# Per-tile scratch for the layer-norm stage of layers 1 to 3 on the Vector engine

A Trainium2 kernel in raw Bass, reviewed for correctness before it was run.

## The reference

~~~python
import numpy as np
import jax
import jax.numpy as jnp
def _softmax(x, axis=-1):
    return jax.nn.softmax(x, axis=axis)
def _gelu(x):
    return jax.nn.gelu(x, approximate=True)
def _silu(x):
    return jax.nn.silu(x)
def _sigmoid(x):
    return jax.nn.sigmoid(x)
def _layernorm(x, axis=-1, eps=1e-05):
    m = jnp.mean(x, axis=axis, keepdims=True)
    v = jnp.var(x, axis=axis, keepdims=True)
    return (x - m) / jnp.sqrt(v + eps)
def _scatter_add(tgt, idx, src, axis=0):
    return tgt.at[idx].add(src)
def _segment_sum(src, seg, n):
    return jax.ops.segment_sum(src, seg, n)
kernel_name = 'mk_adj_resnorm_d4_adj_r2_e7fe7d'
def setup_inputs(seed: int=0):
    np.random.seed(seed)
    _w = jnp.asarray
    def _rec_inputs():
        import jax
        import jax.numpy as jnp
        _gk = jax.random.key(seed)
        x = -0.0005963 + 1.001 * jax.random.normal(jax.random.fold_in(_gk, 1), (2048, 256), jnp.float32)
        _a = jax.random.bernoulli(jax.random.fold_in(_gk, 2), 0.000976562, (2048, 2048))
        _a = jnp.logical_or(_a, jnp.swapaxes(_a, -1, -2))
        _a = jnp.logical_or(_a, jnp.eye(2048, dtype=bool))
        _af = _a.astype(jnp.float32)
        adj = _af
        return (x, adj)
    x, adj = _rec_inputs()
    def _L0_gnn_setup():
        import jax, jax.numpy as jnp
        import numpy as np
        N = 3072
        D_IN = 256
        D_OUT = 256
        DENSITY = 0.005
        key = jax.random.key(seed)
        ks = jax.random.split(key, 12)
        x = jax.random.normal(ks[0], (N, D_IN), dtype=jnp.float32)
        adj_a = (jax.random.uniform(ks[1], (N, N)) < DENSITY).astype(jnp.float32)
        adj_b = (jax.random.uniform(ks[2], (N, N)) < DENSITY).astype(jnp.float32)
        W_sa = jax.random.normal(ks[3], (D_IN, D_OUT), dtype=jnp.float32) * (1.414 / np.sqrt(D_IN + D_OUT))
        a_sa = jax.random.normal(ks[4], (1, 2 * D_OUT), dtype=jnp.float32) * (1.414 / np.sqrt(1 + 2 * D_OUT))
        stdv = 1.0 / np.sqrt(D_OUT)
        W_gcnb = jax.random.uniform(ks[5], (D_IN, D_OUT), minval=-stdv, maxval=stdv, dtype=jnp.float32)
        b_gcnb = jax.random.uniform(ks[6], (D_OUT,), minval=-stdv, maxval=stdv, dtype=jnp.float32)
        s = 1.0 / np.sqrt(2 * D_IN)
        Wa = jax.random.uniform(ks[7], (1, 2 * D_IN), minval=-s, maxval=s, dtype=jnp.float32)
        ba = jax.random.uniform(ks[8], (1,), minval=-s, maxval=s, dtype=jnp.float32)
        Wb = jax.random.uniform(ks[9], (1, 2 * D_IN), minval=-s, maxval=s, dtype=jnp.float32)
        bb = jax.random.uniform(ks[10], (1,), minval=-s, maxval=s, dtype=jnp.float32)
        return {'x': x, 'adj_a': adj_a, 'adj_b': adj_b, 'W_sa': W_sa, 'a_sa': a_sa, 'W_gcnb': W_gcnb, 'b_gcnb': b_gcnb, 'Wa': Wa, 'ba': ba, 'Wb': Wb, 'bb': bb}
    _L0_gnn_all = _L0_gnn_setup()
    _L0_gnn_in = {k: v for k, v in _L0_gnn_all.items() if k in ('W_sa', 'a_sa', 'W_gcnb', 'b_gcnb', 'Wa', 'ba', 'Wb', 'bb')}
    del _L0_gnn_all
    def _L1_gnn_setup():
        import jax, jax.numpy as jnp
        import numpy as np
        N = 4096
        D_IN = 256
        HEADS = 8
        DPH = 256 // HEADS
        EDGE_P = 0.01
        key = jax.random.key(seed)
        k1, k2, k3 = jax.random.split(key, 3)
        H = jax.random.normal(k1, (N, D_IN), dtype=jnp.float32)
        adj = (jax.random.uniform(k2, (N, N)) < EDGE_P).astype(jnp.float32)
        limit = float(np.sqrt(6.0 / (D_IN + DPH)))
        W = jax.random.uniform(k3, (HEADS, D_IN, DPH), jnp.float32, -limit, limit)
        b = jnp.zeros((HEADS, DPH), jnp.float32)
        return {'H': H, 'adj': adj, 'W': W, 'b': b}
    _L1_gnn_all = _L1_gnn_setup()
    _L1_gnn_in = {k: v for k, v in _L1_gnn_all.items() if k in ('W', 'b')}
    del _L1_gnn_all
    def _L2_gnn_setup():
        import jax, jax.numpy as jnp
        import numpy as np
        N = 4096
        IN_F = 256
        OUT_F = 256
        key = jax.random.key(seed)
        k1, k2, k3, k4 = jax.random.split(key, 4)
        input = jax.random.normal(k1, (N, IN_F), dtype=jnp.float32)
        adj = jax.random.uniform(k2, (N, N), dtype=jnp.float32)
        W = jax.random.normal(k3, (OUT_F, IN_F), dtype=jnp.float32) / np.sqrt(IN_F)
        b = jax.random.normal(k4, (OUT_F,), dtype=jnp.float32) * 0.01
        return {'input': input, 'adj': adj, 'W': W, 'b': b}
    _L2_gnn_all = _L2_gnn_setup()
    _L2_gnn_in = {k: v for k, v in _L2_gnn_all.items() if k in ('W', 'b')}
    del _L2_gnn_all
    def _L3_gnn_setup():
        import jax, jax.numpy as jnp
        import numpy as np
        EPS = 1e-08
        key = jax.random.key(seed)
        k1, k2, k3, k4 = jax.random.split(key, 4)
        N, IN, OUT = (4096, 256, 256)
        x = jax.random.normal(k1, (N, IN), dtype=jnp.float32)
        adj = jax.random.uniform(k2, (N, N), dtype=jnp.float32)
        W = jax.random.normal(k3, (OUT, IN), dtype=jnp.float32) * (1.0 / np.sqrt(IN))
        b = jax.random.normal(k4, (OUT,), dtype=jnp.float32) * 0.01
        return {'x': x, 'adj': adj, 'W': W, 'b': b}
    _L3_gnn_all = _L3_gnn_setup()
    _L3_gnn_in = {k: v for k, v in _L3_gnn_all.items() if k in ('W', 'b')}
    del _L3_gnn_all
    return {'x': x, 'adj': adj, 'L0_gnn_W_sa': _L0_gnn_in['W_sa'], 'L0_gnn_a_sa': _L0_gnn_in['a_sa'], 'L0_gnn_W_gcnb': _L0_gnn_in['W_gcnb'], 'L0_gnn_b_gcnb': _L0_gnn_in['b_gcnb'], 'L0_gnn_Wa': _L0_gnn_in['Wa'], 'L0_gnn_ba': _L0_gnn_in['ba'], 'L0_gnn_Wb': _L0_gnn_in['Wb'], 'L0_gnn_bb': _L0_gnn_in['bb'], 'L1_gnn_W': _L1_gnn_in['W'], 'L1_gnn_b': _L1_gnn_in['b'], 'L2_gnn_W': _L2_gnn_in['W'], 'L2_gnn_b': _L2_gnn_in['b'], 'L3_gnn_W': _L3_gnn_in['W'], 'L3_gnn_b': _L3_gnn_in['b']}
def reference(x, adj, L0_gnn_W_sa, L0_gnn_a_sa, L0_gnn_W_gcnb, L0_gnn_b_gcnb, L0_gnn_Wa, L0_gnn_ba, L0_gnn_Wb, L0_gnn_bb, L1_gnn_W, L1_gnn_b, L2_gnn_W, L2_gnn_b, L3_gnn_W, L3_gnn_b):
    import jax
    import jax.numpy as jnp
    def _L0_gnn_ref(x, adj_a, adj_b, W_sa, a_sa, W_gcnb, b_gcnb, Wa, ba, Wb, bb):
        import jax, jax.numpy as jnp
        import numpy as np
        N = 3072
        D_IN = 256
        D_OUT = 256
        DENSITY = 0.005
        type_sum_a = adj_a @ x
        type_sum_b = adj_b @ x
        attn_a = jax.nn.sigmoid(jnp.concatenate([type_sum_a, x], axis=1) @ Wa.T + ba)
        attn_b = jax.nn.sigmoid(jnp.concatenate([type_sum_b, x], axis=1) @ Wb.T + bb)
        h = x @ W_sa
        Hd = h.shape[1]
        s_left = h @ a_sa[0, :Hd]
        s_right = h @ a_sa[0, Hd:]
        scores = s_left[:, None] + s_right[None, :]
        e = jnp.where(adj_a != 0, jnp.exp(-jax.nn.leaky_relu(scores, 0.01)), 0.0)
        attn = e / (jnp.sum(e, axis=1, keepdims=True) + 1e-05)
        x_a = attn @ h
        x_b = adj_b @ (x @ W_gcnb) + b_gcnb
        return jax.nn.sigmoid(attn_a * x_a + attn_b * x_b)
    def _L1_gnn_ref(H, adj, W, b):
        import jax, jax.numpy as jnp
        import numpy as np
        N = 4096
        D_IN = 256
        HEADS = 8
        DPH = 256 // HEADS
        EDGE_P = 0.01
        H_ = jnp.einsum('nd,hde->hne', H, W)
        out = jnp.einsum('nm,hme->hne', adj, H_) + b[:, None, :]
        return jnp.transpose(out, (1, 0, 2)).reshape(H.shape[0], HEADS * DPH)
    def _L2_gnn_ref(input, adj, W, b):
        import jax, jax.numpy as jnp
        import numpy as np
        N = 4096
        IN_F = 256
        OUT_F = 256
        h = jnp.einsum('ni,oi->no', input, W) + b
        return adj @ h
    def _L3_gnn_ref(x, adj, W, b):
        import jax, jax.numpy as jnp
        import numpy as np
        EPS = 1e-08
        deg = adj.sum(axis=1)
        dis = (deg + EPS) ** (-0.5)
        a_norm = dis[:, None] * adj * dis[None, :]
        h = a_norm @ x
        return h @ W.T + b
    x = _layernorm(x + _L0_gnn_ref(x, adj, adj, L0_gnn_W_sa, L0_gnn_a_sa, L0_gnn_W_gcnb, L0_gnn_b_gcnb, L0_gnn_Wa, L0_gnn_ba, L0_gnn_Wb, L0_gnn_bb), axis=-1)
    x = _layernorm(x + _L1_gnn_ref(x, adj, L1_gnn_W, L1_gnn_b), axis=-1)
    x = _layernorm(x + _L2_gnn_ref(x, adj, L2_gnn_W, L2_gnn_b), axis=-1)
    x = _layernorm(x + _L3_gnn_ref(x, adj, L3_gnn_W, L3_gnn_b), axis=-1)
    return x
_drawn_inputs = setup_inputs
def setup_inputs(seed=0):
    import zlib
    import numpy as np
    out = dict(_drawn_inputs(seed))
    spreads = {'L1_gnn_b': (0.0, 0.1)}
    factors = {'L0_gnn_b_gcnb': 4.246, 'L2_gnn_b': 4.111, 'L3_gnn_b': 8.0}
    for name, (base, spread) in spreads.items():
        noise = np.random.default_rng([zlib.crc32(name.encode()), seed]).standard_normal(out[name].shape)
        drawn = base * np.exp(spread * noise) if base else spread * noise
        out[name] = jnp.asarray(drawn.astype(out[name].dtype))
    for name, factor in factors.items():
        out[name] = (out[name] * factor).astype(out[name].dtype)
    return out
~~~

## The kernel before

This version failed with a data race:

~~~text
RaceCondition: Single-core race (core 0)
WRITE(v) without proper synchronization with prior op READ(v) which is DVE instruction #578, but this WRITE is only synchronized with DVE instructions through #577.
Prior Instruction I-1983 : DVE TensorScalarPtr wait:S[rs_ready]>=R[DVE_tmp_1980] out=[dt.float32@x32_set:R[DVE_tmp_1938][[4096, 128], [1, 256]]] in=[dt.float32@v_set:[[512, 128], [1, 256]], dt.float32@mv_set:[[8, 128], [1, 1]], dt.float32@rs_set:[[4, 128], [1, 1]]] op0=AluOpType.subtract reverse0=False op1=AluOpType.mult reverse1=False apply_transpose=False is_tensor_scalar_addr=False is_scalar_tensor_tensor=False is_tensor_tensor_scan=False negate_second_output=False  update:S[xn_ready]++1
Current Instruction I-1989 : DVE TensorScalarPtr out=[dt.float32@v_set:[[512, 128], [1, 256]]] in=[dt.float32@ps_set+3072:[[4096, 128], [1, 256]], dt.float32@scale_set:R[DVE_tmp_1994][[48, 128], [1, 1]], dt.float32@x32_set:R[DVE_tmp_2002][[4096, 128], [1, 256]]] op0=AluOpType.mult reverse0=False op1=AluOpType.add reverse1=False apply_transpose=False is_tensor_scalar_addr=False is_scalar_tensor_tensor=True is_tensor_tensor_scan=False negate_second_output=False 
~~~

~~~python
from contextlib import ExitStack
import concourse.bass as bass
from concourse import mybir
F32 = mybir.dt.float32
F16 = mybir.dt.float16
ALU = mybir.AluOpType
ACT = mybir.ActivationFunctionType
P = 128
CI = 512
LN_EPS = 1e-5
DEN_EPS = 1e-5
DEG_EPS = 1e-8
SLOPE = 0.01
def build(nc, x, adj, W_sa, a_sa, W_gcnb, b_gcnb, Wa, ba, Wb, bb, W1, b1, W2, b2, W3, b3, out):
    N, D = x.shape
    T = N // P
    K = D // P
    C = N // CI
    TC = CI // P
    Q = T // TC
    HEADS, _, DPH = W1.shape
    LAYERS = 3
    STEPS = LAYERS * C
    HI, LO = 0, 1
    U, ONE, V = D, D + 2, D + 2
    GW = D + 4
    with ExitStack() as ctx:
        def sb(name, shape, dt=F32):
            return ctx.enter_context(nc.sbuf_tensor(name, shape, dt))
        def sem(name):
            return ctx.enter_context(nc.semaphore(name))
        adjT = sb("adjT", [P, C, T, CI], F16)
        rows = sb("rows", [P, TC * N])
        adj_in = rows[:, :].rearrange("p (s n) -> p s n", s=TC)
        xs = rows[:, :].bitcast(F16).rearrange("p (l h t d) -> p l h t d", l=2, h=2, t=T)
        x_in = sb("x_in", [P, TC, D])
        y = x_in
        xT = sb("xT", [P, K, TC, P])
        x32 = sb("x32", [P, T, D])
        h1 = sb("h1", [P, T, D + 2])
        gs = sb("gs", [P, 2, T, GW], F16)
        sl = sb("sl", [P, 2, N])
        YT = sl[:, 0, 0:K * CI].rearrange("p (k n) -> p k n", k=K)
        lr = sb("lr", [P, TC, CI])
        er = sb("er", [P, TC, CI])
        w_raw = lr[:, 0:2, :].rearrange("p l (k n) -> p l k n", k=K)
        a_bc = er[:, 0, :]
        products = er[:, 1:3, :].rearrange("p a (k d) -> p (a k) d", d=D)
        wH = sb("wH", [P, K, D + 1])
        wG = sb("wG", [P, K, GW])
        wL = sb("wL", [P, LAYERS, K, D])
        wl = sb("wl", [P, K])
        wl_rep = sb("wl_rep", [P, K, P])
        bias = sb("bias", [P, 1 + LAYERS, D])
        bab = sb("bab", [P, 2])
        ident = sb("ident", [P, P])
        srs = sb("srs", [P, 2, T])
        vab = sb("vab", [P, T, 2])
        scale = sb("scale", [P, LAYERS, T])
        bscale = sb("bscale", [P, LAYERS, T])
        btmp = sb("btmp", [P, D])
        ab = sb("ab", [P, TC, 2])
        rd = sb("rd", [P, TC])
        v = sb("v", [P, 2, D])
        st = sb("st", [P, TC, 6])
        mv = sb("mv", [P, TC, 2])
        rs = sb("rs", [P, TC])
        half = sb("half", [P, D])
        minus_half = sb("minus_half", [P, T])
        ps = ctx.enter_context(nc.psum_tensor("ps", [P, 8, CI], F32))
        H_BANK, G_BANK, X_BANK, S_BANK = 4, 5, 6, 7
        XA = TC
        Z_BANK = 4
        x_loaded = [sem(f"x_loaded{i}") for i in range(TC)]
        adj_loaded = [sem(f"adj_loaded{i}") for i in range(TC)]
        early_weights = sem("early_weights")
        late_weights = sem("late_weights")
        ident_ready = sem("ident_ready")
        tables_ready = sem("tables_ready")
        folded = sem("folded")
        w_transposed = sem("w_transposed")
        w_copied = sem("w_copied")
        x_transposed = sem("x_transposed")
        xT_copied = sem("xT_copied")
        x_kept = sem("x_kept")
        adj_transposed = sem("adj_transposed")
        act_copied = sem("act_copied")
        dve_copied = sem("dve_copied")
        hg_done = sem("hg_done")
        hg_copied = sem("hg_copied")
        g_split = sem("g_split")
        sl_done = sem("sl_done")
        sl_copied = sem("sl_copied")
        xb_done = sem("xb_done")
        xb_read = sem("xb_read")
        lr_ready = sem("lr_ready")
        exp_done = sem("exp_done")
        e_ready = sem("e_ready")
        e_used = sem("e_used")
        ab_ready = sem("ab_ready")
        ab_tanh = sem("ab_tanh")
        sum_ready = sem("sum_ready")
        sum_tanh = sem("sum_tanh")
        xn_ready = sem("xn_ready")
        hi_ready = sem("hi_ready")
        split_ready = sem("split_ready")
        var_ready = sem("var_ready")
        rs_ready = sem("rs_ready")
        dis_ready = sem("dis_ready")
        bias_temp = sem("bias_temp")
        bias_added = sem("bias_added")
        yt_done = sem("yt_done")
        yt_copied = sem("yt_copied")
        z_done = sem("z_done")
        dve_done = sem("dve_done")
        stored = sem("stored")
        x_t = x.rearrange("(t p) d -> t p d", p=P)
        adj_t = adj.rearrange("(t p) n -> t p n", p=P)
        out_c = out.rearrange("(c t p) d -> c p t d", p=P, t=TC)
        EARLY, LATE = 3 + 4 + 3, 2 + K + 3
        def split_step(s, layers=LAYERS):
            layer = s // C
            if not isinstance(layer, int):
                layer = layer.with_bounds(min_val=0, max_val=layers - 1)
            return layer, s % C
        def row(v1):
            return v1.rearrange("(a n) -> a n", a=1)
        block = ctx.enter_context(nc.Block())
        @block.sync
        def _(sp):
            def load(c, it):
                sp.dma_start(x_in[:, it, :], x_t[c * TC + it]).then_inc(x_loaded[it], 16)
            def load_adj(c, it):
                sp.dma_start(adj_in[:, it, :], adj_t[c * TC + it]).then_inc(adj_loaded[it], 16)
            for it in range(TC):
                load(0, it)
                load_adj(0, it)
            with sp.Fori(1, C) as c:
                for it in range(TC):
                    t = c * TC + it
                    sp.wait_ge(x_transposed, t - TC + 1)
                    sp.wait_ge(x_kept, t - TC + 1)
                    load(c, it)
                    sp.wait_ge(adj_transposed, Q * (t - TC + 1))
                    load_adj(c, it)
            for c in range(C):
                sp.wait_ge(xn_ready, LAYERS * T + (c + 1) * TC)
                sp.dma_start(out_c[c], x32[:, c * TC:(c + 1) * TC, :]).then_inc(stored, 16)
            sp.wait_ge(stored, 16 * C)
        @block.gpsimd
        def _(pool):
            for l, w in ((1, W2), (2, W3)):
                pool.dma_start(w_raw[:, l - 1], w.rearrange("(k p) i -> p k i", p=P)).then_inc(late_weights, 16)
            for k in range(K):
                pool.dma_start(wL[:, 0, k, :].rearrange("p (h e) -> p h e", h=HEADS),
                               W1[:, k * P:(k + 1) * P, :].rearrange("h p e -> p h e")).then_inc(late_weights, 16)
            for n, b in enumerate((b1.rearrange("h e -> (h e)"), b2, b3)):
                pool.dma_start(bias[:, n + 1, :], row(b).broadcast_to([P, D])).then_inc(late_weights, 16)
            nc.gpsimd.memset(ident[:, :], 0.0).then_inc(ident_ready, 1)
            pool.wait_ge(ident_ready, 1)
            nc.gpsimd.affine_select(out=ident[:, :], in_=ident[:, :], compare_op=ALU.not_equal, fill=1.0,
                                    base=0, pattern=[[-1, P]], channel_multiplier=1).then_inc(ident_ready, 1)
            nc.gpsimd.memset(h1[:, :, D:D + 1], 1.0)
            nc.gpsimd.memset(gs[:, HI, :, ONE:ONE + 1], 1.0)
            nc.gpsimd.memset(gs[:, HI, :, ONE + 1:GW], 0.0)
            nc.gpsimd.memset(gs[:, LO, :, ONE:GW], 0.0)
            nc.gpsimd.memset(half[:, :], 0.5)
            nc.gpsimd.memset(minus_half[:, :], -0.5)
            nc.gpsimd.memset(scale[:, 0:2, :], 1.0)
            nc.gpsimd.memset(bscale[:, 0:1, :], 1.0)
            nc.gpsimd.memset(bscale[:, 2:3, :], 1.0).then_inc(tables_ready, 1)
            pool.wait_ge(tables_ready, 1)
            with pool.Fori(0, C) as c:
                for it in range(TC):
                    pool.wait_ge(x_loaded[it], 16 * (c + 1))
                    nc.gpsimd.tensor_tensor(x32[:, bass.ds(c * TC + it, 1), :], x_in[:, it:it + 1, :],
                                            half[:, :].rearrange("p (o d) -> p o d", o=1), ALU.add).then_inc(x_kept, 1)
            pool.wait_ge(late_weights, 16 * LATE)
            pool.sem_inc(bias_added, 1)
            def inverse_root(count, a, b):
                pool.wait_ge(var_ready, count)
                nc.gpsimd.tensor_tensor(rs[:, a:b], rs[:, a:b], minus_half[:, a:b], ALU.pow).then_inc(rs_ready, 1)
            def add_bias(n, l, t):
                pool.wait_ge(split_ready, n + 1)
                pool.wait_ge(bias_added, n + 1)
                nc.gpsimd.tensor_tensor(btmp[:, :], bias[:, bass.ds(l + 1, 1), :],
                                        bscale[:, bass.ds(l, 1), bass.ds(t, 1)].broadcast_to([P, 1, D]),
                                        ALU.mult).then_inc(bias_temp, 1)
                pool.wait_ge(bias_temp, n + 1)
                nc.gpsimd.tensor_tensor(x32[:, bass.ds(t, 1), :], x32[:, bass.ds(t, 1), :], btmp[:, :],
                                        ALU.add).then_inc(bias_added, 1)
            with pool.Fori(0, C) as c:
                inverse_root(c + 1, 0, TC)
                for it in range(TC):
                    add_bias(c * TC + it, 0, c * TC + it)
            nc.gpsimd.tensor_tensor(scale[:, 2, :], scale[:, 2, :], minus_half[:, :], ALU.pow
                                    ).then_inc(dis_ready, 1)
            with pool.Fori(0, STEPS - C) as s:
                l, c = split_step(s, LAYERS - 1)
                for pair in range(TC // 2):
                    inverse_root(C + 2 * s + pair + 1, 2 * pair, 2 * pair + 2)
                    for it in (2 * pair, 2 * pair + 1):
                        add_bias(T + s * TC + it, l + 1, c * TC + it)
            with pool.Fori(STEPS - C, STEPS) as s:
                for pair in range(TC // 2):
                    inverse_root(C + 2 * s + pair + 1, 2 * pair, 2 * pair + 2)
        @block.scalar
        def _(act):
            act.dma_start(wH[:, :, 0:D], W_sa.rearrange("(k p) e -> p k e", p=P)).then_inc(early_weights, 16)
            act.dma_start(a_bc, a_sa.broadcast_to([P, 2 * D])).then_inc(early_weights, 16)
            act.dma_start(wG[:, :, 0:D], W_gcnb.rearrange("(k p) e -> p k e", p=P)).then_inc(early_weights, 16)
            for n, w in enumerate((Wa, Wb)):
                for half in range(2):
                    act.dma_start(wG[:, :, D + 2 * half + n],
                                  w[0, half * D:(half + 1) * D].rearrange("(k p) -> p k", p=P),
                                  allow_slow_non_contiguous=True).then_inc(early_weights, 16)
            for n, b in enumerate((ba, bb)):
                act.dma_start(bab[:, n:n + 1], row(b).broadcast_to([P, 1])).then_inc(early_weights, 16)
            act.dma_start(bias[:, 0, :], row(b_gcnb).broadcast_to([P, D])).then_inc(early_weights, 16)
            act.sem_inc(xT_copied, 1)
            act.sem_inc(act_copied, 2)
            act.sem_inc(hg_copied, 1)
            act.sem_inc(sl_copied, 1)
            for l in range(1, LAYERS):
                act.wait_ge(w_transposed, l)
                nc.scalar.activation(wL[:, l, :, :].rearrange("p k n -> p (k n)"), ps[:, l - 1, :],
                                     ACT.Copy).then_inc(w_copied, 1)
            with act.Fori(0, C) as c:
                for it in range(TC):
                    t = c * TC + it
                    act.wait_ge(x_transposed, t + 1)
                    nc.scalar.activation(xT[:, :, it, :], ps[:, X_BANK, 0:D].rearrange("p (k n) -> p k n", k=K),
                                         ACT.Copy).then_inc(xT_copied, 1)
                    for q in range(2):
                        act.wait_ge(adj_transposed, Q * t + q + 1)
                        nc.scalar.activation(adjT[:, bass.ds(c, 1), TC * q:TC * (q + 1), it * P:(it + 1) * P],
                                             ps[:, q, :].rearrange("p (r n) -> p r n", r=TC),
                                             ACT.Copy).then_inc(act_copied, 1)
                    act.wait_ge(hg_done, 2 * t + 1)
                    nc.scalar.activation(h1[:, bass.ds(t, 1), 0:D], ps[:, H_BANK, 0:D], ACT.Copy)
                    act.wait_ge(hg_done, 2 * t + 2)
                    nc.scalar.activation(gs[:, HI, bass.ds(t, 1), 0:U + 2], ps[:, G_BANK, 0:U + 2],
                                         ACT.Copy).then_inc(hg_copied, 1)
                act.wait_ge(sl_done, c + 1)
                nc.scalar.activation(sl[:, 0, bass.ds(c * CI, CI)], ps[:, S_BANK, :], ACT.Copy)
                nc.scalar.activation(sl[:, 1, bass.ds(c * CI, CI)], ps[:, S_BANK, :], ACT.Copy,
                                     scale=SLOPE).then_inc(sl_copied, 1)
            with act.Fori(0, C) as c:
                for jt in range(T):
                    act.wait_ge(lr_ready, c * T + jt + 1)
                    nc.scalar.activation(lr[:, jt % TC, :], lr[:, jt % TC, :], ACT.Exp,
                                         bias=srs[:, 1, jt:jt + 1], scale=-1.0).then_inc(exp_done, 1)
                    if jt == TC:
                        act.wait_ge(ab_ready, c + 1)
                        nc.scalar.activation(ab[:, :, :], ab[:, :, :], ACT.Tanh, scale=0.5).then_inc(ab_tanh, 1)
                for it in range(TC):
                    act.wait_ge(sum_ready, c * TC + it + 2)
                    nc.scalar.activation(y[:, it, :], y[:, it, :], ACT.Tanh, scale=0.5).then_inc(sum_tanh, 1)
                for it in range(TC):
                    t = c * TC + it
                    act.wait_ge(xn_ready, t + 1)
                    nc.scalar.activation(xs[:, 0, HI, bass.ds(t, 1), :], x32[:, bass.ds(t, 1), :],
                                         ACT.Copy).then_inc(hi_ready, 1)
            def evacuate(s):
                for k in range(K):
                    act.wait_ge(yt_done, K * s + k + 1)
                    nc.scalar.activation(YT[:, k, :], ps[:, bass.ds((s % 2) * K + k, 1), :],
                                         ACT.Copy).then_inc(yt_copied, 1)
            def split_hi(s):
                l, c = split_step(s, LAYERS - 1)
                for it in range(TC):
                    act.wait_ge(xn_ready, T + s * TC + it + 1)
                    nc.scalar.activation(xs[:, bass.ds((l + 1) % 2, 1), HI,
                                            bass.ds(c * TC + it, 1), :],
                                         x32[:, bass.ds(c * TC + it, 1), :], ACT.Copy,
                                         scale=scale[:, bass.ds(l + 1, 1), bass.ds(c * TC + it, 1)]
                                         ).then_inc(hi_ready, 1)
            evacuate(0)
            act.wait_ge(dis_ready, 1)
            with act.Fori(1, STEPS - C + 1) as s:
                split_hi(s - 1)
                evacuate(s)
            with act.Fori(STEPS - C + 1, STEPS) as s:
                evacuate(s)
        @block.vector
        def _(dve):
            done = [0]
            class Chain:
                def __init__(self, turn=0, per=0):
                    self.base, self.per, self.k, self.turn = done[0], per, 0, turn
                def __call__(self, ins):
                    self.k += 1
                    ins.then_inc(dve_done, 1)
                def wait(self):
                    dve.wait_ge(dve_done, self.turn * self.per + (self.base + self.k))
                def end(self, turns=1):
                    assert turns == 1 or self.k == self.per, self.k
                    done[0] = self.base + self.k * turns
            dve.sem_inc(dve_copied, 2)
            dve.sem_inc(e_ready, TC)
            dve.sem_inc(g_split, 1)
            dve.sem_inc(xb_read, 1)
            dve.sem_inc(sum_ready, 1)
            dve.wait_ge(early_weights, 16 * EARLY)
            chain = Chain()
            for k in range(K):
                nc.vector.tensor_tensor_reduce(products[:, 2 * k, :], wH[:, k, 0:D], a_bc[:, D:2 * D], 1.0, 0.0, ALU.mult, ALU.add,
                                               wH[:, k, D:D + 1])
                chain(nc.vector.tensor_tensor_reduce(products[:, 2 * k + 1, :], wH[:, k, 0:D], a_bc[:, 0:D], 1.0, 0.0, ALU.mult,
                                                     ALU.add, wl[:, k:k + 1]))
            dve.wait_ge(ident_ready, 2)
            chain.wait()
            for k in range(K):
                nc.vector.tensor_scalar(wl_rep[:, k, :], ident[:, :], 0.0, wl[:, k:k + 1], ALU.mult,
                                        ALU.add).then_inc(folded, 1)
            chain.end()
            with dve.Fori(0, C) as c:
                for it in range(TC):
                    t = c * TC + it
                    for q in range(2, 4):
                        dve.wait_ge(adj_transposed, Q * t + q + 1)
                        nc.vector.tensor_copy(adjT[:, bass.ds(c, 1), TC * q:TC * (q + 1), it * P:(it + 1) * P],
                                              ps[:, q, :].rearrange("p (r n) -> p r n", r=TC)
                                              ).then_inc(dve_copied, 1)
                    dve.wait_ge(hg_copied, t + 2)
                    nc.vector.tensor_scalar(srs[:, 0, bass.ds(t, 1)], ps[:, H_BANK, D:D + 1], 1.0 - SLOPE, None,
                                            ALU.mult)
                    nc.vector.tensor_scalar(srs[:, 1, bass.ds(t, 1)], ps[:, H_BANK, D:D + 1], -SLOPE, None,
                                            ALU.mult)
                    nc.vector.tensor_tensor(vab[:, bass.ds(t, 1), :], ps[:, G_BANK, V:V + 2], bab[:, :], ALU.add)
                    nc.vector.tensor_tensor(gs[:, LO, bass.ds(t, 1), 0:U + 2], ps[:, G_BANK, 0:U + 2],
                                            gs[:, HI, bass.ds(t, 1), 0:U + 2], ALU.subtract).then_inc(g_split, 1)
            dve.wait_ge(sl_copied, C + 1)
            dve.wait_ge(tables_ready, 1)
            dve.wait_ge(late_weights, 16 * LATE)
            dve.wait_ge(w_copied, LAYERS - 1)
            dve.wait_ge(g_split, T + 1)
            dve.wait_ge(x_kept, T)
            with dve.Fori(0, C) as c:
                chain = Chain(c, 8)
                def leaky(jt):
                    dve.wait_ge(e_ready, c * T + jt + 1)
                    nc.vector.scalar_tensor_tensor(
                        out=lr[:, jt % TC, :], in0=sl[:, 0, bass.ds(c * CI, CI)], scalar=srs[:, 0, jt:jt + 1],
                        in1=sl[:, 1, bass.ds(c * CI, CI)], op0=ALU.add, op1=ALU.max).then_inc(lr_ready, 1)
                def mask(jt):
                    dve.wait_ge(exp_done, c * T + jt + 1)
                    dve.wait_ge(e_used, c * T + jt + 1)
                    nc.vector.tensor_tensor(er[:, jt % TC, :], lr[:, jt % TC, :], adjT[:, bass.ds(c, 1), jt, :],
                                            ALU.mult).then_inc(e_ready, 1)
                leaky(0)
                leaky(1)
                for jt in range(T):
                    if jt + 2 < T:
                        leaky(jt + 2)
                    mask(jt)
                    if jt == TC - 1:
                        dve.wait_ge(xb_done, c + 1)
                        nc.vector.tensor_tensor(ab[:, :, :], ps[:, 0:TC, U:U + 2], vab[:, bass.ds(c * TC, TC), :],
                                                ALU.add).then_inc(ab_ready, 1)
                        nc.vector.tensor_copy(bscale[:, 1, bass.ds(c * TC, TC)], ps[:, 0:TC, ONE])
                        nc.vector.tensor_scalar(scale[:, 2, bass.ds(c * TC, TC)], ps[:, 0:TC, ONE], DEG_EPS, None,
                                                ALU.add)
                        for it in range(TC):
                            ins = nc.vector.tensor_tensor(y[:, it, :], ps[:, it, 0:D], bias[:, 0, :], ALU.add)
                            if it == TC - 1:
                                ins.then_inc(xb_read, 1)
                    if jt == TC + 2:
                        dve.wait_ge(ab_tanh, c + 1)
                        chain(nc.vector.tensor_scalar(ab[:, :, :], ab[:, :, :], 0.5, 0.5, ALU.mult, ALU.add))
                        chain.wait()
                        dve.wait_ge(xb_read, c + 2)
                        for it in range(TC):
                            ins = nc.vector.tensor_scalar(y[:, it, :], y[:, it, :], ab[:, it, 1:2], None, ALU.mult)
                        chain(ins)
                dve.wait_ge(e_used, (c + 1) * T + TC)
                chain(nc.vector.tensor_scalar(rd[:, :], ps[:, XA:XA + TC, D], DEN_EPS, None, ALU.add))
                chain.wait()
                chain(nc.vector.reciprocal(rd[:, :], rd[:, :]))
                chain.wait()
                chain(nc.vector.tensor_tensor(rd[:, :], rd[:, :], ab[:, :, 0], ALU.mult))
                chain.wait()
                for it in range(TC):
                    ins = nc.vector.scalar_tensor_tensor(out=y[:, it, :], in0=ps[:, XA + it, 0:D],
                                                         scalar=rd[:, it:it + 1], in1=y[:, it, :],
                                                         op0=ALU.mult, op1=ALU.add)
                    ins.then_inc(sum_ready, 1)
                for it in range(TC):
                    dve.wait_ge(sum_tanh, c * TC + it + 1)
                    ins = nc.vector.scalar_tensor_tensor(out=y[:, it, :], in0=y[:, it, :], scalar=0.5,
                                                         in1=x32[:, bass.ds(c * TC + it, 1), :],
                                                         op0=ALU.mult, op1=ALU.add)
                chain(ins)
                chain.wait()
                for it in range(TC):
                    ins = nc.vector.bn_stats(st[:, it, :], y[:, it, :])
                chain(ins)
                chain.wait()
                dve.nop(nofuse=True)
                for it in range(TC):
                    ins = nc.vector.bn_aggr(mv[:, it, :], st[:, it, :])
                chain(ins)
                chain.wait()
                nc.vector.tensor_scalar(rs[:, :], mv[:, :, 1], LN_EPS, None, ALU.add).then_inc(var_ready, 1)
                dve.wait_ge(rs_ready, c + 1)
                for it in range(TC):
                    nc.vector.tensor_scalar(x32[:, bass.ds(c * TC + it, 1), :], y[:, it, :], mv[:, it, 0:1],
                                            rs[:, it:it + 1], ALU.subtract, ALU.mult).then_inc(xn_ready, 1)
                for it in range(TC):
                    t = c * TC + it
                    dve.wait_ge(hi_ready, t + 1)
                    ins = nc.vector.tensor_tensor(xs[:, 0, LO, bass.ds(t, 1), :], x32[:, bass.ds(t, 1), :],
                                                  xs[:, 0, HI, bass.ds(t, 1), :], ALU.subtract)
                    ins.then_inc(split_ready, 1)
            chain.end(C)
            dve.wait_ge(dis_ready, 1)
            def norm(s, chain, last):
                l, c = split_step(s, LAYERS if last else LAYERS - 1)
                for pair in range(TC // 2):
                    for i in range(2):
                        it = 2 * pair + i
                        dve.wait_ge(z_done, s * TC + it + 1)
                        dve.wait_ge(bias_added, s * TC + it + 2)
                        ins = nc.vector.scalar_tensor_tensor(
                            out=v[:, i, :], in0=ps[:, Z_BANK + it, 0:D],
                            scalar=scale[:, bass.ds(l, 1), bass.ds(c * TC + it, 1)],
                            in1=x32[:, bass.ds(c * TC + it, 1), :], op0=ALU.mult, op1=ALU.add)
                    chain(ins)
                    chain.wait()
                    for i in range(2):
                        ins = nc.vector.bn_stats(st[:, i, :], v[:, i, :])
                    chain(ins)
                    chain.wait()
                    dve.nop(nofuse=True)
                    for i in range(2):
                        ins = nc.vector.bn_aggr(mv[:, i, :], st[:, i, :])
                    chain(ins)
                    chain.wait()
                    nc.vector.tensor_scalar(rs[:, 2 * pair:2 * pair + 2], mv[:, 0:2, 1], LN_EPS, None,
                                            ALU.add).then_inc(var_ready, 1)
                    dve.wait_ge(rs_ready, C + 2 * s + pair + 1)
                    for i in range(2):
                        it = 2 * pair + i
                        nc.vector.tensor_scalar(x32[:, bass.ds(c * TC + it, 1), :], v[:, i, :], mv[:, i, 0:1],
                                                rs[:, it:it + 1], ALU.subtract, ALU.mult).then_inc(xn_ready, 1)
                    if last:
                        continue
                    for i in range(2):
                        it = 2 * pair + i
                        t = c * TC + it
                        dve.wait_ge(hi_ready, T + s * TC + it + 1)
                        nc.vector.scalar_tensor_tensor(
                            out=xs[:, bass.ds((l + 1) % 2, 1), LO, bass.ds(t, 1), :],
                            in0=x32[:, bass.ds(t, 1), :], scalar=scale[:, bass.ds(l + 1, 1), bass.ds(t, 1)],
                            in1=xs[:, bass.ds((l + 1) % 2, 1), HI, bass.ds(t, 1), :],
                            op0=ALU.mult, op1=ALU.subtract).then_inc(split_ready, 1)
            with dve.Fori(0, STEPS - C) as s:
                chain = Chain(s, 6)
                norm(s, chain, False)
            chain.end(STEPS - C)
            with dve.Fori(STEPS - C, STEPS) as s:
                chain = Chain(s - (STEPS - C), 6)
                norm(s, chain, True)
        @block.tensor
        def _(pe):
            pe.sem_inc(e_used, TC)
            pe.wait_ge(ident_ready, 2)
            pe.wait_ge(late_weights, 16 * LATE)
            for l in range(1, LAYERS):
                for ki in range(K):
                    for ko in range(K):
                        ins = pe.transpose(ps[:, l - 1, (ki * K + ko) * P:(ki * K + ko + 1) * P],
                                           w_raw[:, l - 1, ko, ki * P:(ki + 1) * P], ident[:, :])
                ins.then_inc(w_transposed, 1)
            pe.wait_ge(w_copied, LAYERS - 1)
            pe.wait_ge(folded, K)
            with pe.Fori(0, C) as c:
                for it in range(TC):
                    t = c * TC + it
                    pe.wait_ge(x_loaded[it], 16 * (c + 1))
                    pe.wait_ge(xT_copied, t + 1)
                    for k in range(K):
                        ins = pe.transpose(ps[:, X_BANK, k * P:(k + 1) * P], x_in[:, it, k * P:(k + 1) * P],
                                           ident[:, :])
                    ins.then_inc(x_transposed, 1)
                    pe.wait_ge(adj_loaded[it], 16 * (c + 1))
                    for q in range(Q):
                        pe.wait_ge(act_copied if q < 2 else dve_copied, 2 * t + q % 2 + 1)
                        for r in range(TC):
                            jt = q * TC + r
                            ins = pe.transpose(ps[:, q, r * P:(r + 1) * P], adj_in[:, it, jt * P:(jt + 1) * P],
                                               ident[:, :])
                        ins.then_inc(adj_transposed, 1)
                    pe.wait_ge(xT_copied, t + 2)
                    pe.wait_ge(hg_copied, t + 1)
                    pe.wait_ge(g_split, t + 1)
                    for bank, w, width in ((H_BANK, wH, D + 1), (G_BANK, wG, GW)):
                        for k in range(K):
                            ins = pe.matmul(ps[:, bank, 0:width], xT[:, k, it, :], w[:, k, :], start=(k == 0),
                                            stop=(k == K - 1))
                        ins.then_inc(hg_done, 1)
                pe.wait_ge(sl_copied, c + 1)
                for k in range(K):
                    ins = pe.matmul(ps[:, S_BANK, :], wl_rep[:, k, :], xT[:, k, :, :], start=(k == 0),
                                    stop=(k == K - 1))
                ins.then_inc(sl_done, 1)
            pe.wait_ge(act_copied, 2 * T + 2)
            pe.wait_ge(dve_copied, 2 * T + 2)
            pe.wait_ge(hg_copied, T + 1)
            pe.wait_ge(g_split, T + 1)
            pe.wait_ge(sl_copied, C + 1)
            pe.wait_ge(tables_ready, 1)
            with pe.Fori(0, C) as c:
                pe.wait_ge(xb_read, c + 1)
                for jt in range(T):
                    for it in range(TC):
                        for part in (HI, LO):
                            ins = pe.matmul(ps[:, it, 0:GW], adjT[:, bass.ds(c, 1), jt, it * P:(it + 1) * P],
                                            gs[:, part, jt, :], start=(jt == 0 and part == HI),
                                            stop=(jt == T - 1 and part == LO))
                ins.then_inc(xb_done, 1)
                pe.wait_ge(sum_ready, c * TC + 1)
                for jt in range(T):
                    pe.wait_ge(e_ready, c * T + jt + TC + 1)
                    for it in range(TC):
                        ins = pe.matmul(ps[:, XA + it, 0:D + 1], er[:, jt % TC, it * P:(it + 1) * P],
                                        h1[:, jt, 0:D + 1], start=(jt == 0), stop=(jt == T - 1))
                    ins.then_inc(e_used, 1)
            def aggregate(s, k, tiles):
                l, c = split_step(s)
                for jt in tiles:
                    for part in (HI, LO):
                        ins = pe.matmul(ps[:, bass.ds((s % 2) * K + k, 1), :],
                                        xs[:, bass.ds(l % 2, 1), part, jt, k * P:(k + 1) * P],
                                        adjT[:, bass.ds(c, 1), jt, :],
                                        start=(jt == 0 and part == HI), stop=(jt == T - 1 and part == LO))
                return ins
            def project(s):
                pe.wait_ge(yt_copied, K * (s + 1))
                pe.wait_ge(var_ready, C + 2 * s)
                for it in range(TC):
                    for k in range(K):
                        ins = pe.matmul(ps[:, Z_BANK + it, 0:D],
                                        YT[:, k, it * P:(it + 1) * P], wL[:, bass.ds(split_step(s)[0], 1), k, :],
                                        start=(k == 0), stop=(k == K - 1))
                    ins.then_inc(z_done, 1)
            FIRST, REST = range(T - TC), range(T - TC, T)
            def step(s, project_last):
                pe.wait_ge(split_ready, split_step(s)[0] * T + (T - TC))
                aggregate(s, 0, FIRST)
                if project_last:
                    project(s - 1)
                aggregate(s, 1, FIRST)
                pe.wait_ge(split_ready, split_step(s)[0] * T + T)
                for k in range(K):
                    aggregate(s, k, REST).then_inc(yt_done, 1)
            step(0, False)
            with pe.Fori(1, STEPS) as s:
                step(s, True)
            project(STEPS - 1)
_INS = ['x', 'adj', 'L0_gnn_W_sa', 'L0_gnn_a_sa', 'L0_gnn_W_gcnb', 'L0_gnn_b_gcnb', 'L0_gnn_Wa', 'L0_gnn_ba',
        'L0_gnn_Wb', 'L0_gnn_bb', 'L1_gnn_W', 'L1_gnn_b', 'L2_gnn_W', 'L2_gnn_b', 'L3_gnn_W', 'L3_gnn_b']
def kernel(**inputs):
    import numpy as _np
    import concourse.bacc as _bacc
    from concourse import mybir as _mybir
    from concourse.bass_utils import run_bass_kernel_spmd as _run
    nc = _bacc.Bacc("TRN2", target_bir_lowering=False, num_devices=1)
    arrays, args = {}, []
    for name in _INS:
        a = _np.ascontiguousarray(inputs[name])
        arrays[f"in_{name}_dram"] = a
        args.append(nc.dram_tensor(f"in_{name}_dram", a.shape, _mybir.dt.from_np(a.dtype), kind="ExternalInput").ap())
    shape = inputs['x'].shape
    args.append(nc.dram_tensor("out_0_dram", shape, _mybir.dt.float32, kind="ExternalOutput").ap())
    build(nc, *args)
    r = _run(nc, [arrays], core_ids=[0])
    return r.results[0]["out_0_dram"]
~~~

## The change

The norm stage of the last three layers handles the four row tiles of a chunk in two pairs. Both pairs used the same two slots of `v`, so the second pair's write met an unfinished read by the first. The change gives `v` one slot per row tile (`[P, TC, D]`) and indexes it with `2 * pair + i`, so each pair works in its own half. No semaphore wait is added to the path between the pairs.

~~~diff
--- before.py
+++ after.py
@@ -60,9 +60,9 @@
         bscale = sb("bscale", [P, LAYERS, T])
         btmp = sb("btmp", [P, D])
         ab = sb("ab", [P, TC, 2])
         rd = sb("rd", [P, TC])
-        v = sb("v", [P, 2, D])
+        v = sb("v", [P, TC, D])
         st = sb("st", [P, TC, 6])
         mv = sb("mv", [P, TC, 2])
         rs = sb("rs", [P, TC])
         half = sb("half", [P, D])
@@ -421,28 +421,28 @@
                         it = 2 * pair + i
                         dve.wait_ge(z_done, s * TC + it + 1)
                         dve.wait_ge(bias_added, s * TC + it + 2)
                         ins = nc.vector.scalar_tensor_tensor(
-                            out=v[:, i, :], in0=ps[:, Z_BANK + it, 0:D],
+                            out=v[:, 2 * pair + i, :], in0=ps[:, Z_BANK + it, 0:D],
                             scalar=scale[:, bass.ds(l, 1), bass.ds(c * TC + it, 1)],
                             in1=x32[:, bass.ds(c * TC + it, 1), :], op0=ALU.mult, op1=ALU.add)
                     chain(ins)
                     chain.wait()
                     for i in range(2):
-                        ins = nc.vector.bn_stats(st[:, i, :], v[:, i, :])
+                        ins = nc.vector.bn_stats(st[:, i, :], v[:, 2 * pair + i, :])
                     chain(ins)
                     chain.wait()
                     dve.nop(nofuse=True)
                     for i in range(2):
-                        ins = nc.vector.bn_aggr(mv[:, i, :], st[:, i, :])
+                        ins = nc.vector.bn_aggr(mv[:, 2 * pair + i, :], st[:, i, :])
                     chain(ins)
                     chain.wait()
                     nc.vector.tensor_scalar(rs[:, 2 * pair:2 * pair + 2], mv[:, 0:2, 1], LN_EPS, None,
                                             ALU.add).then_inc(var_ready, 1)
                     dve.wait_ge(rs_ready, C + 2 * s + pair + 1)
                     for i in range(2):
                         it = 2 * pair + i
-                        nc.vector.tensor_scalar(x32[:, bass.ds(c * TC + it, 1), :], v[:, i, :], mv[:, i, 0:1],
+                        nc.vector.tensor_scalar(x32[:, bass.ds(c * TC + it, 1), :], v[:, 2 * pair + i, :], mv[:, i, 0:1],
                                                 rs[:, it:it + 1], ALU.subtract, ALU.mult).then_inc(xn_ready, 1)
                     if last:
                         continue
                     for i in range(2):
~~~

## The check

The check is the build for the chip, then a run in the instruction-level simulator with its race detector on. The run must end, and the outputs must be finite and agree with the reference within bounds. The ways it can end:

A. it passes
B. a data race: two accesses to the same memory (SBUF, PSUM or DRAM) that nothing orders, a PSUM bank conflict among them
C. a semaphore race: a wait that different increments can meet, or an increment or clear that is not ordered with a wait and can change what the wait sees
D. deadlock or hang: instructions wait on each other for ever, whether the build finds the cycle, the simulator stops, or the run times out
E. NaN or inf turns up in an output or on the way
F. wrong values: finite, but they differ from the reference by more than the check allows
G. a read of memory that was never written or still holds another tile's data, or an access out of bounds
H. the build refuses the kernel: no space, an operand or instruction that the hardware rules do not allow, or a check of the builder such as low-precision accumulation
I. the chip stops the program with an error

## The review, before the run

Sizes: N=2048, D=256, T=16, TC=4, C=4, STEPS=12. `norm` runs eight trips with `last=False` and four with `last=True`, two pairs each.

**The reported race on `v`.** It arose in the last loop, where `continue` skips the `hi_ready` waits that order the pairs in the earlier loop.
- Pair 0 now uses `v[:, 0:2]` and pair 1 uses `v[:, 2:4]`, so the reported overlap is gone.
- On the next trip pair 0 rewrites `v[:, 0:2]`. The old readers precede pair 1's `scalar_tensor_tensor`, whose `dve_done` was awaited by `chain.wait()`.
- Pair 1's slots are covered the same way by the next trip's pair 0 chain.

**Other scratch.**
- `st` keeps two slots. Pair 0's `bn_aggr` reads are awaited before pair 1's `bn_stats` writes.
- `rs[:, 2*pair:2*pair+2]` passes DVE to Pool through `var_ready` and back through `rs_ready`. Its rewrite one trip later follows chain waits. Safe.
- `mv` is rewritten only after chain waits that follow its last readers. No race.

**PSUM.** `project(s)` waits for `var_ready >= C + 2*s`, which is after the reads of banks 4 to 7 by step s-1. Unchanged.

**Counts.**
- Three chain calls per pair give 6 per trip, which matches `Chain(..., 6)`.
- `bias_added` ends at 1+16+32=49, and the largest wait is 44+3+2=49.
- `z_done` reaches 48.
- `split_ready` reaches 16+32=48, as the last `step` asks.
- `xn_ready` ends at 16+48=64, and the last output wait is 48+16=64.
- No hang appears.

**Space.** `v` grows from 2 KiB to 4 KiB per partition. The declared tensors add up to about 211,770 bytes. The Trainium skill's SBUF page gives about 208 KiB usable, or 212,992 bytes. This fits, with little more than 1 KiB to spare.

**Values: `mv` (least trusted place).** The write now uses the tile index:
`nc.vector.bn_aggr(mv[:, 2 * pair + i, :], st[:, i, :])`.
Both readers keep the pair-local index:
`rs[:, 2 * pair:2 * pair + 2], mv[:, 0:2, 1]` and `v[:, 2 * pair + i, :], mv[:, i, 0:1]`.

- Pair 0 writes `mv[:, 0:2]` and reads `mv[:, 0:2]`, which is right.
- Pair 1 writes `mv[:, 2:4]` and reads `mv[:, 0:2]`, which holds pair 0's statistics from the same trip.
- So `rs[:, 2:4]` is built from the variances of tiles 0 and 1. Tiles 2 and 3 are centred with the means of tiles 0 and 1 and scaled by their deviations.
- Nothing in `norm` reads `mv[:, 2:4]`. The layer-0 loop indexes `mv[:, it]` on both sides and is correct.

The stale entries are written and ordered, so neither the race detector nor the uninitialised-read check objects. The variances are valid and `LN_EPS` is added, so no NaN follows.

**Size of the error.** Half the rows of each of the three layers are hit: tiles 2 and 3 of every chunk.
- The adjacency has about 4 random neighbours per row plus the self loop, and the degree varies widely from row to row.
- In layer 1, W1 has variance limit²/3 ≈ 0.0069, so each neighbour adds about 256·0.0069 ≈ 1.8 to a row's variance.
- A row of degree 3 has variance near 6 and a row of degree 8 near 15, so the deviations differ by about 1.5 times.
- Normalising one row by another's statistics therefore gives errors of tens of percent.
- The wrong rows then feed the next aggregation and spread to correct rows. The last layer repeats the mistake on the output itself.
- No reasonable bound admits this.

**Chances:** A 2%, B 3%, C 1%, D 1%, E 1%, F 87%, G 1%, H 3%, I 1%.

Forecast: F

## The result

The version gave wrong values.

~~~text
output 0 (2048, 256): relative error 3.495e-01 (under 2e-2 is asked for); farthest at (441, 61): -10.02377986907959 for -3.196044921875
~~~

## The repair

A later version passed the same check. Against the failing version:

~~~diff
--- before.py
+++ after.py
@@ -422,26 +422,26 @@
                         dve.wait_ge(z_done, s * TC + it + 1)
                         dve.wait_ge(bias_added, s * TC + it + 2)
                         ins = nc.vector.scalar_tensor_tensor(
-                            out=v[:, 2 * pair + i, :], in0=ps[:, Z_BANK + it, 0:D],
+                            out=v[:, it, :], in0=ps[:, Z_BANK + it, 0:D],
                             scalar=scale[:, bass.ds(l, 1), bass.ds(c * TC + it, 1)],
                             in1=x32[:, bass.ds(c * TC + it, 1), :], op0=ALU.mult, op1=ALU.add)
                     chain(ins)
                     chain.wait()
                     for i in range(2):
-                        ins = nc.vector.bn_stats(st[:, i, :], v[:, 2 * pair + i, :])
+                        ins = nc.vector.bn_stats(st[:, 2 * pair + i, :], v[:, 2 * pair + i, :])
                     chain(ins)
                     chain.wait()
                     dve.nop(nofuse=True)
                     for i in range(2):
-                        ins = nc.vector.bn_aggr(mv[:, 2 * pair + i, :], st[:, i, :])
+                        ins = nc.vector.bn_aggr(mv[:, 2 * pair + i, :], st[:, 2 * pair + i, :])
                     chain(ins)
                     chain.wait()
-                    nc.vector.tensor_scalar(rs[:, 2 * pair:2 * pair + 2], mv[:, 0:2, 1], LN_EPS, None,
+                    nc.vector.tensor_scalar(rs[:, 2 * pair:2 * pair + 2], mv[:, 2 * pair:2 * pair + 2, 1], LN_EPS, None,
                                             ALU.add).then_inc(var_ready, 1)
                     dve.wait_ge(rs_ready, C + 2 * s + pair + 1)
                     for i in range(2):
                         it = 2 * pair + i
-                        nc.vector.tensor_scalar(x32[:, bass.ds(c * TC + it, 1), :], v[:, 2 * pair + i, :], mv[:, i, 0:1],
+                        nc.vector.tensor_scalar(x32[:, bass.ds(c * TC + it, 1), :], v[:, it, :], mv[:, it, 0:1],
                                                 rs[:, it:it + 1], ALU.subtract, ALU.mult).then_inc(xn_ready, 1)
                     if last:
                         continue
~~~

## Which parts matter

Each of these was run through the same check:

- the repair without its part at lines 425 to 425 (from `out=v[:, 2 * pair + i, :], in0=ps[:, Z_BANK + it, 0:D],`) of the failing version: passed the check
- only the part of the repair at lines 436 to 439 (from `ins = nc.vector.bn_aggr(mv[:, 2 * pair + i, :], st[:, i, :])`) of the failing version: gave wrong values ("output 0 (2048, 256): relative error 7.013e+00 (under 2e-2 is asked for); farthest at (264, 154): -73.41194152832031 for -2.300434112548828")
- the repair without its part at lines 431 to 431 (from `ins = nc.vector.bn_stats(st[:, i, :], v[:, 2 * pair + i, :])`) of the failing version: gave wrong values ("output 0 (2048, 256): relative error 7.246e+00 (under 2e-2 is asked for); farthest at (832, 151): 71.95870208740234 for 3.353933095932007")
- the repair without its part at lines 444 to 444 (from `nc.vector.tensor_scalar(x32[:, bass.ds(c * TC + it, 1), :], v[:, 2 * p`) of the failing version: gave wrong values ("output 0 (2048, 256): relative error 7.749e-02 (under 2e-2 is asked for); farthest at (1946, 74): 0.7595169544219971 for -0.032819490879774094")
- only the part of the repair at lines 425 to 425 (from `out=v[:, 2 * pair + i, :], in0=ps[:, Z_BANK + it, 0:D],`) of the failing version: gave wrong values, as before
- only the part of the repair at lines 431 to 431 (from `ins = nc.vector.bn_stats(st[:, i, :], v[:, 2 * pair + i, :])`) of the failing version: gave wrong values, as before

## Why

**The fault.** The change gave `mv` per-tile indices on the writing side only. The write is now
`nc.vector.bn_aggr(mv[:, 2 * pair + i, :], st[:, i, :])`.
The two readers in `norm` still use the pair-local index. One takes `mv[:, 0:2, 1]` to form `rs[:, 2 * pair:2 * pair + 2]`. The other takes `mv[:, i, 0:1]` as the mean in the final `tensor_scalar`.

**What each pair computes.** For pair 0, `2 * pair + i` equals `i`, so writer and readers agree. For pair 1 the statistics go to `mv[:, 2:4]`, which no later line of `norm` reads. The `rs` line then takes the variances that pair 0 left in `mv[:, 0:2]` on the same trip. So `rs[:, 2:4]` holds the inverse deviations of tiles 0 and 1, and tiles 2 and 3 are centred and scaled with them.

Every stale entry is finite, written and ordered, so nothing fails before the comparison. The named element fits: row 441 is in row tile 3 (441 // 128), a pair-1 tile of chunk 0. The check reports -10.02 there for -3.196, and 3.495e-01 overall.

**Which repair lines matter.**
- The lines 436 to 439 part makes `rs` read `mv[:, 2 * pair:2 * pair + 2, 1]`. It also makes `bn_aggr` read `st[:, 2 * pair + i, :]`.
- Line 431 makes `bn_stats` write those same `st` slots. It is needed only because the part above moved the reader. Without it the error is 7.246e+00, and 436 to 439 alone give 7.013e+00. By the code, `bn_aggr` for pair 1 then reads `st[:, 2:4]`, last written by the final trip of the layer-0 loop, so the variances come from layer 0.
- Line 431 alone leaves the result "as before". Pair 1's statistics then stay unread in `st[:, 2:4]`, and `bn_aggr` for pair 1 aggregates pair 0's `st[:, 0:2]` into `mv[:, 2:4]`, which is unread too.
- Line 444 makes the mean `mv[:, it, 0:1]`. Without it the error is 7.749e-02, so wrong means alone fail the bound.
- Line 425 has no effect: `it` is `2 * pair + i`, the repair passes without it, and alone it changes nothing. The `v[:, it, :]` in line 444 is likewise only another spelling.

In the failing runs shown, the named rows 441, 264, 832 and 1946 lie in row tiles 3, 2, 6 and 15. Each of these is tile 2 or 3 of its chunk, so each belongs to pair 1.

The repair cures the fault: every statistic is written and read at the tile's own index. The earlier race on `v` was not reported again for the failing version, so widening `v` served its purpose.

**What is not settled.** The `st` re-indexing is probably not needed in itself. Keeping `st[:, i, :]` on both sides and changing only the two `mv` readers should give right values (not run). Putting `bn_aggr` back to `mv[:, i, :]` should do so too (not run). The full error against 7.749e-02 suggests that the variances carry more of the error than the means, but the two effects need not add.

## On a chip

A chip would give the same kind of wrong values, because the wrong `mv` slots are named in the instructions themselves and no timing is involved. This rests on the code; no chip run is shown.

## The review in hindsight

The review named the cause and chose the right letter. The deciding step was to set the writer's index beside both readers' indices and evaluate them per pair: "Pair 1 writes `mv[:, 2:4]` and reads `mv[:, 0:2]`, which holds pair 0's statistics from the same trip." It then noted that nothing in `norm` reads `mv[:, 2:4]`, and that the stale entries are written and ordered, which excluded a race and an uninitialised read; valid variances plus `LN_EPS` excluded NaN.

It also estimated the size of the error from the spread of row degrees instead of stopping at the mismatch. "Errors of tens of percent" agrees with the measured 3.495e-01. The runs bear out its claim that both means and variances were wrong: with only the mean left wrong, the error is still 7.749e-02, against 3.495e-01 with both wrong.

It treated `st` as sound with two slots, which no run contradicts; the `st` failures appear only where the reader's index was moved without the writer's.

## What to carry to other kernels

When a change widens or re-indexes a scratch buffer, list every write and read of each buffer it touches and evaluate the indices for each trip, not only the first, where old and new forms agree. An index changed on one side only can leave the reader with older, valid data that a race detector and an uninitialised-read check accept. The runs without the `st` writer's change show it again: moving one side of a producer and consumer pair made the error larger.
